# A change to a kernel

A Trainium2 kernel in raw Bass. Each change is traced through the code before it is run; then its result is given, and at the end why.

## The inputs

From the reference program:

~~~python
kernel_name = 'mk_gnn_resnorm_d1_gnn_r8_10d2af'
~~~

The reference program's inputs, by name, type and shape:

~~~text
x: float32 [6250, 256]
src: int32 [206250]
dst: int32 [206250]
edge_attr_16: float32 [206250, 16]
edge_attr_4: float32 [206250, 4]
L0_gnn_W_up0: float32 [64, 64]
L0_gnn_W_up1: float32 [64, 64]
L0_gnn_M1: float32 [16, 64]
L0_gnn_M2: float32 [64, 64]
L0_gnn_M3: float32 [64, 64]
L0_gnn_M4: float32 [64, 256]
L0_gnn_W_lin0: float32 [64, 64]
L0_gnn_W_lin1: float32 [64, 64]
L0_gnn_Wsc0: float32 [64, 64]
L0_gnn_Wsc1: float32 [64, 64]
L0_gnn_Wc0: float32 [64, 5]
L0_gnn_Wc1: float32 [64, 4]
L0_gnn_WB0: float32 [64, 64]
L0_gnn_WB1: float32 [64, 64]
L0_gnn_gamma0: float32 [64]
L0_gnn_beta0: float32 [64]
L0_gnn_gamma1: float32 [64]
~~~

## The kernel

This version passes the check below. Parts that the changes do not touch are left out, as marked.

~~~python
from contextlib import ExitStack
import concourse.bass as bass
from concourse import mybir
P = 128
C = 64
COMP = 4
F = COMP * C
R = 16
N = 6250
E = 206250
G = 4
U = 4
W = 32
SETCOLS = G // 2 * P
PAIRCOLS = 2 * SETCOLS
# ... lines 16 to 21 stand in the diff
CH = 200
CHUNKS = HALF // CH
UPT = 5
XRING = 4
OUTRING = 3
UPCHUNKS = NODES // (UPT * P)
NTILES = HALF // P
RING = 5
# ... lines 30 to 36 stand in the diff
f32 = mybir.dt.float32
f32r = mybir.dt.float32r
i32 = mybir.dt.int32
u32 = mybir.dt.uint32
ALU = mybir.AluOpType
ACT = mybir.ActivationFunctionType
# ... lines 43 to 54 stand in the diff
     (2, 3, 0), (3, 3, 1), (2, 2, 2), (3, 2, 3)),
)
STARTS = SCHEDULE[0][:4]
STOPS = SCHEDULE[1][-4:]
def build(nc, x_pairs, x_sets, src, dst, sh, rbf, w, out):
    up_table = nc.dram_tensor("up_table", (NODES, F), f32, kind="Internal").ap()
    with ExitStack() as whole:
        def sb(name, shape, dt=f32, ctx=whole):
            return ctx.enter_context(nc.sbuf_tensor(name, shape, dt))
        def sem(name):
            return whole.enter_context(nc.semaphore(name))
        wts = sb("wts", [P, 11, P])
        m1d = sb("m1d", [2 * R, P])
        m4 = sb("m4", [P, F])
        wc0 = sb("wc0", [P, 5])
        wc1 = sb("wc1", [P, 4])
        gamma0 = sb("gamma0", [P, 1])
        beta0 = sb("beta0", [P, 1])
        gamma1 = sb("gamma1", [P, 1])
        ident = sb("ident", [P, P])
        pair = sb("pair", [P, P])
        eps = sb("eps", [P, 1])
        fold = sb("fold", [P, W])
        acc = sb("acc", [P, 2, ACCW])
        x_all = sb("x_all", [P, COMP, HALF])
        with ExitStack() as edges:
            src_all = sb("src_all", [P, TILES], u32, edges)
            rel = sb("rel", [P, TILES], f32, edges)
            sh_all = sb("sh_all", [P, TILES, COMP], f32, edges)
            start_row = sb("start_row", [1, GROUPS], i32, edges)
            passes = sb("passes", [1, 1], i32, edges)
            columns = sb("columns", [P, W], f32, edges)
            rbf_first = sb("rbf_first", [2 * R, 2, PAIRCOLS], f32, edges)
            sh_loaded = sem("sh_loaded")
            prepare(nc, w, x_pairs, src, dst, sh, rbf, rbf_first, wts, m1d, m4, wc0, wc1, gamma0, beta0, gamma1, ident, pair,
                    fold, eps, acc, up_table, src_all, rel, sh_all, start_row, passes, columns, sh_loaded, sem)
            edge_phase(nc, edges, rbf, rbf_first, x_sets, x_all, up_table, m1d, m4, wts, fold, acc, src_all, rel, sh_all,
                       start_row, passes, columns, sh_loaded, sem)
        with ExitStack() as nodes:
            node_phase(nc, nodes, x_all, wts, wc0, wc1, gamma0, beta0, gamma1, ident, pair, eps, acc, out, sem)
def prepare(nc, w, x_pairs, src, dst, sh, rbf, rbf_first, wts, m1d, m4, wc0, wc1, gamma0, beta0, gamma1, ident, pair, fold, eps,
            acc, up_table, src_all, rel, sh_all, start_row, passes, columns, sh_loaded, sem):
# ... lines 97 to 107 left out
    moved = sem("up_moved")
# ... lines 109 to 112 left out
    blocks = GROUPS // TBLOCK
    lo, hi = slice(0, C), slice(C, 2 * C)
    LOWEST, SPREAD, HIGHEST = 2, 4, 8
    with ExitStack() as ctx:
        def sb(name, shape, dt=f32):
            return ctx.enter_context(nc.sbuf_tensor(name, shape, dt))
        xin = sb("xin", [P, XRING, 2, UPT * P])
        up_out = sb("up_out", [P, OUTRING, UPT, F])
        dst_i = sb("dst_i", [P, TILES], i32)
        iota_i = sb("iota_i", [P, W], i32)
        low = sb("low", [P, GROUPS])
        low_t = sb("low_t", [TBLOCK, blocks])
        low_b = sb("low_b", [TBLOCK, blocks, P])
        start = sb("start", [P, GROUPS])
# ... lines 127 to 129 left out
        up_ps = ctx.enter_context(nc.psum_tensor("up_ps", [P, 2, UPT + 1, F], f32))
        window_ps = ctx.enter_context(nc.psum_tensor("window_ps", [P, 2, 512], f32))
        rows = up_table.rearrange("(p n) f -> p n f", p=P)
        block = ctx.enter_context(nc.Block())
        @block.sync
        def _(sp):
            def load(c):
                if c >= XRING:
                    sp.wait_ge(product, c - XRING + 1)
                sp.dma_start(xin[:, c % XRING], x_pairs[:, c]).then_inc(x_loaded[c % XRING], 16)
            sp.wait_ge(up_cleared, 1)
            for tile, a, b in ((UP_A, "W_up0", "W_up1"), (UP_B, "W_up1", "W_up1")):
                sp.dma_start(wts[lo, tile, lo], w[a]).then_inc(up_weights, 16)
                sp.dma_start(wts[hi, tile, hi], w[b]).then_inc(up_weights, 16)
            load(0)
            sp.dma_start(dst_i[:, :], dst).then_inc(dst_loaded, 16)
            for c in range(1, UPCHUNKS):
                load(c)
            sp.dma_start(src_all[:, :], src).then_inc(src_loaded, 16)
            for g in range(2):
                sp.dma_start(rbf_first[:, g, :], rbf[g]).then_inc(src_loaded, 16)
            sp.wait_ge(src_loaded, 48)
        @block.tensor
        def _(pe):
            def multiply(c):
                pe.wait_ge(x_loaded[c % XRING], c // XRING * 16 + 16)
                if c >= 2:
                    pe.wait_ge(moved, c - 1)
                for t in range(UPT):
                    nc.tensor.matmul(up_ps[:, c % 2, t, 0:P], xin[:, c % XRING, 0, t * P:(t + 1) * P],
                                     wts[:, UP_A, :], start=True, stop=True)
                    last = nc.tensor.matmul(up_ps[:, c % 2, t, P:2 * P], xin[:, c % XRING, 1, t * P:(t + 1) * P],
                                            wts[:, UP_B, :], start=True, stop=True)
                last.then_inc(product, 1)
# ... lines 164 to 168 left out
            for k in range(blocks):
                last = nc.tensor.transpose(window_ps[0:TBLOCK, 0, k * P:(k + 1) * P],
                                           low[:, k * TBLOCK:(k + 1) * TBLOCK], ident[:, :])
            last.then_inc(transposed, 1)
# ... lines 173 to 175 left out
            for k in range(blocks):
                last = nc.tensor.matmul(window_ps[:, 1, k * TBLOCK:(k + 1) * TBLOCK], low_b[:, k, :],
                                        ident[0:TBLOCK, 0:TBLOCK], start=True, stop=True)
            last.then_inc(transposed, 1)
            for c in range(4, UPCHUNKS):
# ... lines 181 to 184 left out
        def _(act):
            for c in range(UPCHUNKS):
# ... lines 187 to 189 left out
                nc.scalar.activation(up_out[:, c % OUTRING], up_ps[:, c % 2, 0:UPT, :], ACT.Identity).then_inc(moved, 1)
                act.wait_ge(moved, c + 1)
                act.dma_start(rows[:, c * UPT:(c + 1) * UPT, :], up_out[:, c % OUTRING]).then_inc(stored[c % OUTRING], 16)
            act.dma_start(sh_all[:, :, :], sh).then_inc(sh_loaded, 16)
            for b in range(OUTRING):
                act.wait_ge(stored[b], 16 * -(-(UPCHUNKS - b) // OUTRING))
        @block.gpsimd
        def _(pool):
            nc.gpsimd.iota(iota_i[:, :], pattern=[[1, W]], base=0, channel_multiplier=0).then_inc(iota_made, 1)
            nc.gpsimd.memset(ident[:, :], 0.0).then_inc(zeroed, 1)
            nc.gpsimd.memset(pair[:, :], 0.0).then_inc(zeroed, 1)
# ... lines 201 to 209 left out
            for r in range(2):
                put(m1d[r * R:(r + 1) * R, r * C:(r + 1) * C], w["M1"])
            for tile, name in ((M2D, "M2"), (M3D, "M3"), (WB0D, "WB0"), (WB1D, "WB1"), (SC0D, "Wsc0"),
                               (SC1D, "Wsc1")):
                put(wts[lo, tile, lo], w[name])
                put(wts[hi, tile, hi], w[name])
            put(wts[lo, LIN0_LO, lo], w["W_lin0"])
            put(wts[lo, LIN1_LO, lo], w["W_lin1"])
            put(wts[hi, LIN1_HI, lo], w["W_lin1"])
# ... lines 219 to 223 left out
            for n, shift in enumerate((0, C, -C)):
                nc.gpsimd.affine_select(out=pair[:, :], in_=pair[:, :], compare_op=ALU.not_equal, fill=1.0,
                                        base=shift, pattern=[[-1, P]], channel_multiplier=1).then_inc(made, 1)
                pool.wait_ge(made, n + 2)
            for n in range(P // W):
                nc.gpsimd.affine_select(out=fold[:, :], in_=fold[:, :], compare_op=ALU.not_equal, fill=1.0,
                                        base=-W * n, pattern=[[-1, W]], channel_multiplier=1).then_inc(made, 1)
                pool.wait_ge(made, n + 5)
        @block.vector
        def _(dve):
            count = [0]
            def step(ins):
                count[0] += 1
                ins.then_inc(done, 1)
                dve.wait_ge(done, count[0])
            nc.vector.memset(wts[:, UP_A:UP_B + 1, :], 0.0).then_inc(up_cleared, 1)
            nc.vector.memset(wts[:, UP_B + 1:, :], 0.0).then_inc(cleared, 1)
            nc.vector.memset(m1d[:, :], 0.0).then_inc(cleared, 1)
# ... lines 242 to 246 left out
            step(nc.vector.tensor_reduce(low[:, :], rel[:, :].rearrange("p (g t) -> p g t", t=G), X, ALU.min))
            assert count[0] == LOWEST
            dve.wait_ge(transposed, 1)
            step(nc.vector.tensor_reduce(low_t[:, :],
                                         window_ps[0:TBLOCK, 0, :].rearrange("g (k p) -> g k p", p=P), X, ALU.min))
            step(nc.vector.tensor_copy(low_b[:, :, :], low_t[:, :].unsqueeze(2).broadcast_to([TBLOCK, blocks, P])))
            assert count[0] == SPREAD
            nc.vector.memset(acc[:, :, :], 0.0)
            dve.wait_ge(transposed, 2)
            step(nc.vector.tensor_copy(start[:, :], window_ps[:, 1, 0:GROUPS]))
            step(nc.vector.tensor_copy(start_row[:, :], start[0:1, :]))
            rel3 = rel[:, :].rearrange("p (g t) -> p g t", t=G)
            step(nc.vector.tensor_tensor(rel3, rel3, start[:, :].unsqueeze(2).broadcast_to([P, GROUPS, G]),
                                         ALU.subtract))
            step(nc.vector.tensor_reduce(high[:, :], rel[:, :], X, ALU.max))
            assert count[0] == HIGHEST
            dve.wait_ge(weights, 16 * 29)
            nc.vector.tensor_scalar(m4[:, 3 * C:4 * C], m4[:, 3 * C:4 * C], 3.0 ** -0.5, None,
                                    ALU.mult).then_inc(scaled, 1)
            dve.wait_ge(transposed, 3)
            step(nc.vector.tensor_reduce(high_1[:, :], window_ps[0:1, 0, 0:P], X, ALU.max))
            step(nc.vector.tensor_copy(high_i[:, 0:1], high_1[:, :]))
# ... lines 269 to 279 stand in the diff
    xg = sb("xg", [P, U, G, F])
# ... lines 281 to 291 stand in the diff
    gathered = [sem(f"gathered{b}") for b in range(U)]
    idx_staged = sem("idx_staged")
    gather_gate = sem("gather_gate")
    tile_gate = sem("tile_gate")
    x_all_loaded = sem("x_all_loaded")
    mlp_product = sem("mlp_product")
    mlp_active = sem("mlp_active")
    radial_ready = sem("radial_ready")
    columns_made = sem("columns_made")
    onehot_made = sem("onehot_made")
    shot_made = sem("shot_made")
    prod_ready = sem("prod_ready")
    summed = sem("summed")
    moved = sem("moved")
    folded = sem("folded")
    added = sem("added")
    per_pass = [*rbf_loaded, x_all_loaded, idx_staged, gather_gate, tile_gate, mlp_product, mlp_active, radial_ready, columns_made,
                onehot_made, shot_made, prod_ready, summed, moved, folded, added]
    n_passes = nc.values_load(passes[0:1, 0:1], min_val=1, max_val=N // W + 1)
    with nc.Fori(0, n_passes) as k:
        earlier = k * (16 * G * (GROUPS // U))
# ... lines 313 to 415 stand in the diff
                    nc.vector.tensor_tensor(
# ... lines 417 to 428 stand in the diff
                        o[:, :, 0:5:4, :], rad[:, :, 0:2 * C].rearrange("p t (s c) -> p t s c", c=C),
                        rows[:, :, 0:C].unsqueeze(2).broadcast_to([P, G, 2, C]), ALU.mult)
                    nc.vector.tensor_tensor(
                        o[:, :, 1:4, :], rad[:, :, 2 * C:3 * C].unsqueeze(2).broadcast_to([P, G, 3, C]),
                        vector_rows, ALU.mult)
# ... lines 434 to 504 stand in the diff
                            else:
                                o = o.rearrange("n (s c) -> n s c", c=C)[:, 0:harmonic + 1:harmonic, :]
                                terms = terms[:, 4 + harmonic:3:-harmonic, :]
                            last = nc.tensor.matmul(o, shot[:, b, tile, harmonic, :], terms,
# ... lines 509 to 554 stand in the diff
            @block.vector
            def _(dve):
                nc.vector.tensor_scalar(rel[:, :], rel[:, :], float(-W), None, ALU.add)
                nc.vector.tensor_scalar(start_row[:, :], start_row[:, :], float(W), float(N), ALU.add, ALU.min)
def node_phase(nc, ctx, x_all, wts, wc0, wc1, gamma0, beta0, gamma1, ident, pair, eps, acc, out, sem):
    def sb(name, shape, dt=f32):
        return ctx.enter_context(nc.sbuf_tensor(name, shape, dt))
    o_all = sb("o_all", [P, COMP, HALF])
    sums = sb("sums", [P, 2, CHUNKS])
    tot = sb("tot", [P, 4])
    stat = sb("stat", [P, 12])
    dense_phase(nc, wts, wc0, wc1, x_all, o_all, sums, acc, sem)
    norm_scales(nc, gamma0, beta0, gamma1, pair, eps, o_all, sums, tot, stat, sem)
    finish(nc, x_all, o_all, stat, ident, eps, out, sem)
def dense_phase(nc, wts, wc0, wc1, x_all, o_all, sums, acc, sem):
    a_ready = sem("a_ready")
    squares = sem("squares")
    lines = sem("lines")
    poly = sem("poly")
# ... lines 574 to 576 left out
    with ExitStack() as ctx:
        def sb(name, shape):
            return ctx.enter_context(nc.sbuf_tensor(name, shape, f32))
        sq = sb("sq", [P, 2, COMP, CH])
        line = sb("line", [P, 2, 2, CH])
        vv = sb("vv", [P, 2, CH])
        q = sb("q", [P, 2, 2, CH])
        basis = sb("basis", [P, 2, COMP, CH])
        junk = sb("junk", [P, 2, 3, CH])
        a_ps = ctx.enter_context(nc.psum_tensor("a_ps", [P, 2, COMP, 256], f32))
        o_ps = ctx.enter_context(nc.psum_tensor("o_ps", [P, 2, COMP, 256], f32))
        block = ctx.enter_context(nc.Block())
        @block.tensor
        def _(pe):
            def linear(i, b):
                j = i * 2 + b
                if not first(j, 2):
                    pe.wait_ge(b_ready, j - 1)
                for k in range(COMP):
                    wide = (LIN0_LO, LIN1_HI, LIN1_LO, LIN1_HI)[k]
                    for s in range(2):
                        node = j * CH + s * HALF
                        last = nc.tensor.matmul(a_ps[s * C:(s + 1) * C, b, k, 0:CH], wts[:, wide, 0:C],
                                                acc[:, k // 2, node:node + CH], start=True, stop=True)
                last.then_inc(a_ready, 1)
            def outputs(i, b):
                j = i * 2 + b
                if not first(j, 2):
                    pe.wait_ge(o_moved, j - 1)
                pe.wait_ge(b_ready, j + 1)
                for k in range(COMP):
                    nc.tensor.matmul(o_ps[:, b, k, 0:CH], wts[:, SC1D if k else SC0D, :],
                                     x_all[:, k, bass.ds(j * CH, CH)], start=True, stop=False)
                    last = nc.tensor.matmul(o_ps[:, b, k, 0:CH], wts[:, WB1D if k else WB0D, :],
                                            basis[:, b, k, :], start=False, stop=True)
                last.then_inc(o_ready, 1)
            for b in range(2):
                linear(0, b)
            for i in range(CHUNKS // 2):
                for b in range(2):
                    if i < CHUNKS // 2 - 1:
# ... lines 618 to 620 left out
        def _(act):
            def read(i, b):
                j = i * 2 + b
                act.wait_ge(a_ready, j + 1)
                if not first(j, 2):
                    act.wait_ge(b_ready, j - 1)
                nc.scalar.activation(sq[:, b], a_ps[:, b, :, 0:CH], ACT.Square).then_inc(squares, 1)
                for n, wc in enumerate((wc0, wc1)):
                    last = nc.scalar.activation(line[:, b, n, :], a_ps[:, b, 0, 0:CH], ACT.Identity,
                                                bias=wc[:, 0:1], scale=wc[:, 1:2])
                last.then_inc(lines, 1)
            def move(i, b):
                j = i * 2 + b
                act.wait_ge(o_ready, j + 1)
                nc.scalar.activation(o_all[:, 0, bass.ds(j * CH, CH)], o_ps[:, b, 0, 0:CH], ACT.Identity,
                                     accum_out=sums[:, 0, bass.ds(j, 1)])
                nc.scalar.activation(o_all[:, 1:COMP, bass.ds(j * CH, CH)], o_ps[:, b, 1:COMP, 0:CH], ACT.Identity)
                if not first(j, 2):
                    act.wait_ge(o_moved, j - 1)
                nc.scalar.activation(junk[:, b], o_ps[:, b, 1:COMP, 0:CH], ACT.Square,
                                     accum_out=sums[:, 1, bass.ds(j, 1)]).then_inc(o_moved, 1)
            def step(i):
                for b in range(2):
                    read(i, b)
                    move(i - 1, b)
# ... lines 646 to 648 left out
            with act.Fori(2, CHUNKS // 2) as i:
                step(i)
            for b in range(2):
                move(CHUNKS // 2 - 1, b)
        @block.vector
        def _(dve):
            def step(i, b):
                j = i * 2 + b
                dve.wait_ge(squares, j + 1)
                nc.vector.tensor_tensor(vv[:, b], sq[:, b, 1], sq[:, b, 2], ALU.add).then_inc(poly, 1)
                dve.wait_ge(lines, j + 1)
                nc.vector.scalar_tensor_tensor(q[:, b, 0], sq[:, b, 0], wc0[:, 3:4], line[:, b, 0], ALU.mult, ALU.add)
                dve.wait_ge(poly, j * 5 + 1)
                nc.vector.tensor_tensor(vv[:, b], vv[:, b], sq[:, b, 3], ALU.add)
                nc.vector.scalar_tensor_tensor(q[:, b, 1], sq[:, b, 0], wc1[:, 2:3], line[:, b, 1], ALU.mult, ALU.add)\
                  .then_inc(poly, 1)
                dve.wait_ge(poly, j * 5 + 2)
                nc.vector.scalar_tensor_tensor(q[:, b, 0], vv[:, b], wc0[:, 4:5], q[:, b, 0], ALU.mult, ALU.add)\
                  .then_inc(poly, 1)
                nc.vector.scalar_tensor_tensor(q[:, b, 1], vv[:, b], wc1[:, 3:4], q[:, b, 1], ALU.mult, ALU.add)\
                  .then_inc(poly, 1)
                dve.wait_ge(poly, j * 5 + 3)
                nc.vector.tensor_tensor(q[:, b, 0], a_ps[:, b, 0, 0:CH], q[:, b, 0], ALU.mult).then_inc(poly, 1)
                dve.wait_ge(poly, j * 5 + 4)
                if not first(j, 2):
                    dve.wait_ge(o_ready, j - 1)
                nc.vector.tensor_tensor(basis[:, b, 1:COMP, :], a_ps[:, b, 1:COMP, 0:CH],
                                        q[:, b, 1].unsqueeze(1).broadcast_to([P, 3, CH]), ALU.mult)
                dve.wait_ge(poly, j * 5 + 5)
                nc.vector.scalar_tensor_tensor(basis[:, b, 0, :], vv[:, b], wc0[:, 2:3], q[:, b, 0], ALU.mult, ALU.add)\
                  .then_inc(b_ready, 1)
# ... lines 680 to 685 left out
def norm_scales(nc, gamma0, beta0, gamma1, pair, eps, o_all, sums, tot, stat, sem):
# ... lines 687 to 689 left out
    with ExitStack() as ctx:
# ... lines 691 to 695 left out
        def _(dve):
            count = [0]
            def step(ins):
                count[0] += 1
                ins.then_inc(dve_step, 1)
                dve.wait_ge(dve_step, count[0])
# ... lines 702 to 715 left out
        def _(pe):
            pe.wait_ge(dve_step, 2)
            nc.tensor.matmul(ps[:, 0:2], pair[:, :], part[:, 0:2], start=True, stop=True).then_inc(pe_step, 1)
            pe.wait_ge(act_step, 2)
            pe.wait_ge(dve_step, 4)
            nc.tensor.matmul(ps[:, 2:3], pair[:, :], part[:, 2:3], start=True, stop=True).then_inc(pe_step, 1)
# ... lines 722 to 730 left out
def finish(nc, x_all, o_all, stat, ident, eps, out, sem):
# ... lines 732 to 744 left out
    with ExitStack() as ctx:
        y = ctx.enter_context(nc.sbuf_tensor("y", [P, RING, COMP, P], f32))
        st = ctx.enter_context(nc.sbuf_tensor("st", [P, RING, 2, 6], f32))
        mv = ctx.enter_context(nc.sbuf_tensor("mv", [P, RING, 2, 2], f32))
# ... lines 749 to 751 left out
        res = ctx.enter_context(nc.sbuf_tensor("res", [P, RING, 2, F], f32))
        y_ps = ctx.enter_context(nc.psum_tensor("y_ps", [P, RING, 2, F], f32))
        block = ctx.enter_context(nc.Block())
        @block.vector
        def _(dve):
            def vectors(i, b):
# ... lines 758 to 761 left out
                nc.vector.scalar_tensor_tensor(y[:, b, 1:COMP, :], o_all[:, 1:COMP, cols],
                                               stat[:, SCALE1:SCALE1 + 1], x_all[:, 1:COMP, cols],
                                               ALU.mult, ALU.add).then_inc(y1_made, 1)
            def statistics(i, b):
                dve.wait_ge(y_turned, i * RING + b + 1)
                for s in range(2):
                    last = nc.vector.bn_stats(st[:, b, s, :], y_ps[:, b, s, :])
                last.then_inc(ln_stats, 1)
            def moments(i, b):
                dve.wait_ge(ln_stats, i * RING + b + 1)
                dve.sem_inc(ln_gate, 1)
                for s in range(2):
                    last = nc.vector.bn_aggr(mv[:, b, s, :], st[:, b, s, :])
                last.then_inc(ln_moments, 1)
# ... lines 776 to 782 left out
            def step(i, b, ahead=True):
                statistics(i, b)
                if not first(i * RING + b):
                    inverses(*step_at(i, b, -1, RING))
                if ahead:
                    vectors(*step_at(i, b, 2, RING))
                if not first(i * RING + b):
                    shifts(*step_at(i, b, -1, RING))
                moments(i, b)
# ... lines 792 to 803 left out
        def _(pool):
            def scalars(i, b):
                g = i * RING + b
                pool.wait_ge(y0_scaled, g + 1)
                nc.gpsimd.tensor_tensor(y[:, b, 0, :], y[:, b, 0, :], x_all[:, 0, bass.ds(g * P, P)],
                                        ALU.add).then_inc(y0_made, 1)
# ... lines 810 to 815 left out
        def _(act):
# ... lines 817 to 826 left out
            def results(i, b):
# ... lines 828 to 831 left out
                for s in range(2):
                    last = nc.scalar.activation(res[:, b, s, :], y_ps[:, b, s, :], ACT.Identity,
                                                bias=shift[:, b, s:s + 1], scale=rstd[:, b, s:s + 1])
                last.then_inc(res_made, 1)
            def step(i, b, ahead=True):
                if ahead:
                    scale(*step_at(i, b, 3, RING))
                square_root(i, b)
                if not first(i * RING + b):
                    results(*step_at(i, b, -1, RING))
# ... lines 842 to 852 left out
        def _(pe):
            def step(i, b):
                g = i * RING + b
                pe.wait_ge(y0_made, g + 1)
                pe.wait_ge(y1_made, g + 1)
                if not first(g, RING):
                    pe.wait_ge(res_made, g - RING + 1)
                vector = y_ps[:, b, :, C:F].rearrange("p s (c k) -> p k s c", k=3)
                for k in range(COMP):
                    last = nc.tensor.transpose(vector[:, k - 1] if k else y_ps[:, b, :, 0:C], y[:, b, k, :],
                                               ident[:, :])
                last.then_inc(y_turned, 1)
# ... lines 865 to 870 left out
        def _(sp):
            def store(i, b, rows=(P, P)):
                g = i * RING + b
                sp.wait_ge(res_made, g + 1)
# ... lines 875 to 884 left out
            for b in range(RING):
                sp.wait_ge(stored[b], 32 * last_i + (32 if last_i * RING + b <= LAST_FULL else 16))
# ... lines 887 to 920 left out
~~~

## The check

Each version is built for the chip and then run in the instruction-level simulator with its race detector on. The run must end, and the outputs must be finite and agree with the reference within bounds. A version can fail by a data race, a semaphore race, a deadlock, NaN or inf, wrong values, a read of memory that it has not written, or a refusal by the build. The simulator fills memory that was never written with NaN and refuses most reads of bytes that still belong to an earlier tile. The race detector takes semaphore waits and drains, with what follows from them, as order. Queue order serves between TensorE's matmuls and transposes, except in the row-tile case below; on another engine it does not order a compute instruction's write after an earlier compute instruction's read, whatever the distance. It also counts as data races, when nothing orders them, two engines on one PSUM bank and 32-partition quadrant, reads included; two matmuls from different row tiles of one tiling mode into one bank and quadrant; and two Pool instructions in which different Q7 cores both read or both write the same 16 partitions, the cores being counted from each operand's start partition. A wait on an engine's compute instruction covers its earlier compute instructions. Most reads of SBUF or PSUM bytes last written under another tensor's name are refused, padding included.

## Change 1, to the kernel above

~~~diff
--- before.py
+++ after.py
@@ -16,6 +16,8 @@
 GROUPS = -(-E // (U * G * P)) * U
 USED = -(-E // (G * P))
 LAST_I = GROUPS // U - 1
+PAIRS = GROUPS // 2
+AHEAD = 6
 TILES = GROUPS * G
 HALF = -(-N // (2 * P)) * P
 NODES = 2 * HALF
@@ -30,7 +32,7 @@
 ACCW = NODES + W
 EPS = 1e-5
 TBLOCK = 101
-assert USED - LAST_I * U == 3 and HALF % CH == 0 and NTILES % RING == 0 and CHUNKS % 2 == 0 and UPCHUNKS % 2 == 0 and GROUPS % TBLOCK == 0
+assert USED - LAST_I * U == 3 and U == 4 and HALF % CH == 0 and NTILES % RING == 0 and CHUNKS % 2 == 0 and UPCHUNKS % 2 == 0 and GROUPS % TBLOCK == 0
 LAST_FULL = (N - HALF) // P
 LAST_ROWS = N - HALF - LAST_FULL * P
 UP_A, UP_B, M2D, M3D, WB0D, WB1D, SC0D, SC1D, LIN0_LO, LIN1_LO, LIN1_HI = range(11)
@@ -43,12 +45,8 @@
 X = mybir.AxisListType.X
 def first(step, count=1):
     return isinstance(step, int) and step < count
-def following(i, b, count=1):
-    return (i, b + count) if b + count < U else (i + 1, b + count - U)
 def step_at(i, b, d, unroll):
     return i + (b + d) // unroll, (b + d) % unroll
-def preceding(i, b, count=1):
-    return (i, b - count) if b >= count else (i - 1, b - count + U)
 SCHEDULE = (
     ((0, 0, 0), (1, 0, 1), (0, 1, 2), (1, 1, 3), (0, 2, 2), (1, 2, 3), (0, 3, 2), (1, 3, 3)),
     ((2, 0, 0), (3, 0, 1), (2, 1, 2), (3, 1, 3),
@@ -269,11 +267,27 @@
             step(nc.vector.tensor_scalar(high_i[:, 1:2], high_i[:, 0:1], W.bit_length() - 1, None,
                                          ALU.arith_shift_right))
             step(nc.vector.tensor_scalar(passes[:, :], high_i[:, 1:2], 1.0, None, ALU.add))
+FIRST_LAYERS = ((0, 0), (1, 0), (2, 0), (0, 1), (1, 1), (0, 2))
+assert len(FIRST_LAYERS) == AHEAD
+def to_come(w, count):
+    return not isinstance(w, int) or w + count < PAIRS
+def exists(pair, r):
+    return not isinstance(pair, int) or pair * 2 + r < USED
+def last_group(g):
+    return isinstance(g, int) and g == USED - 1
+def run(engine, wave):
+    for w in range(4):
+        wave(*divmod(w, 2))
+    with engine.Fori(2, LAST_I - 1) as i:
+        for q in range(2):
+            wave(i, q)
+    for w in range(PAIRS - 4, PAIRS + 2):
+        wave(*divmod(w, 2))
 def edge_phase(nc, ctx, rbf, rbf_first, x_sets, x_all, up_table, m1d, m4, wts, fold, acc, src_all, rel, sh_all, start_row,
                passes, columns, sh_loaded, sem):
     def sb(name, shape, dt=f32):
         return ctx.enter_context(nc.sbuf_tensor(name, shape, dt))
-    idx = sb("idx", [P, U, G], u32)
+    idx = sb("idx", [P, 2, 2 * G], u32)
     rbf_t = sb("rbf_t", [2 * R, 2, PAIRCOLS])
     hid = sb("hid", [P, 2, PAIRCOLS])
     r3 = sb("r3", [P, 2, PAIRCOLS])
@@ -281,11 +295,11 @@
     prod = sb("prod", [P, 2, G, 8, C])
     shot = sb("shot", [P, U, G, COMP, W])
     quarters = sb("quarters", [P, 2, F])
-    mlp_ps = ctx.enter_context(nc.psum_tensor("mlp_ps", [P, PAIRCOLS], f32))
+    mlp_ps = ctx.enter_context(nc.psum_tensor("mlp_ps", [P, 2, PAIRCOLS], f32))
     radial_ps = ctx.enter_context(nc.psum_tensor("radial_ps", [P, 2, G, F], f32))
-    sum_ps = ctx.enter_context(nc.psum_tensor("sum_ps", [P, 512], f32))
+    sum_ps = ctx.enter_context(nc.psum_tensor("sum_ps", [P, 2, F], f32))
     shared_ps = ctx.enter_context(nc.psum_tensor("shared_ps", [P, 512], f32))
-    folded_ps = shared_ps[:, 0:2 * W].rearrange("p (h w) -> p h w", h=2)
+    folded_ps = shared_ps[:, 0:4 * W].rearrange("p (r h w) -> p r h w", r=2, h=2)
     onehot_ps = shared_ps[:, P:P + G * W].rearrange("p (t w) -> p t w", t=G)
     columns_ps = shared_ps[:, 2 * P:2 * P + W]
     rbf_loaded = [sem(f"rbf_loaded{q}") for q in range(2)]
@@ -313,103 +327,95 @@
         with nc.Block() as block:
             @block.sync
             def _(sp):
-                def load(i, q):
-                    if not first(i, 2):
-                        sp.wait_ge(mlp_product, (i - 1) * 6 + q * 3 + 1)
-                    sp.dma_start(rbf_t[:, q, :], rbf[bass.ds(i * 2 + q, 1), :, :].rearrange("a r c -> r (a c)"))\
-                      .then_inc(rbf_loaded[q], 16)
-                for q in range(2):
-                    load(1, q)
+                def load(p, ring):
+                    if not first(p, 4):
+                        sp.wait_ge(mlp_product, p * 3 - 6)
+                    sp.dma_start(rbf_t[:, ring, :], rbf[bass.ds(p, 1), :, :].rearrange("a r c -> r (a c)"))\
+                      .then_inc(rbf_loaded[ring], 16)
+                def loads(i):
+                    for q in range(2):
+                        load(i * 2 + q, q)
+                loads(1)
                 cuts = [2 + (LAST_I - 1) * k // (COMP + 1) for k in range(COMP + 2)]
                 with sp.Fori(cuts[0], cuts[1]) as i:
-                    for q in range(2):
-                        load(i, q)
+                    loads(i)
                 for k in range(COMP):
                     sp.dma_start(x_all[:, k, :], x_sets[:, k, :]).then_inc(x_all_loaded, 16)
                     with sp.Fori(cuts[k + 1], cuts[k + 2]) as i:
-                        for q in range(2):
-                            load(i, q)
+                        loads(i)
                 sp.wait_ge(x_all_loaded, 16 * COMP)
             @block.scalar
             def _(act):
-                def stage(i, b):
-                    nc.scalar.copy(idx[:, b, :], src_all[:, bass.ds((i * U + b) * G, G)]).then_inc(idx_staged, 1)
-                def restage(i, b):
-                    act.wait_ge(gathered[b], earlier + (i + 1) * (16 * G))
-                    stage(i + 1, b)
-                def hidden(i, q, layer):
-                    act.wait_ge(mlp_product, i * 6 + q * 3 + layer + 1)
-                    o = hid[:, layer] if layer < 2 else r3[:, q]
-                    nc.scalar.activation(o, mlp_ps[:, :], ACT.Silu).then_inc(mlp_active, 1)
-                def move(i, b):
-                    g = i * U + b
-                    act.wait_ge(summed, g + 1)
+                def stage(p, ring):
+                    nc.scalar.copy(idx[:, ring, :], src_all[:, bass.ds(p * (2 * G), 2 * G)]).then_inc(idx_staged, 1)
+                def hidden(n, bank, layer, pair=None, ring=None):
+                    act.wait_ge(mlp_product, n + 1)
+                    if layer == 2 and not first(pair, 2):
+                        act.wait_ge(radial_ready, pair * 2 - 2)
+                    o = hid[:, layer] if layer < 2 else r3[:, ring]
+                    nc.scalar.activation(o, mlp_ps[:, bank, :], ACT.Silu).then_inc(mlp_active, 1)
+                def move(g, ring):
+                    act.wait_ge(summed, g + 1 if ring or last_group(g) else g + 2)
                     if not first(g, 2):
                         act.wait_ge(folded, g - 1)
-                    nc.scalar.activation(quarters[:, b % 2, :], sum_ps[:, 0:F], ACT.Identity)\
-                      .then_inc(moved, 1)
-                def step(i, q, to_hide=True, to_stage=True):
-                    g = i * U + 2 * q
-                    ahead = (i, 1) if q == 0 else (i + 1, 0)
-                    if to_hide:
-                        hidden(*ahead, 0)
-                    if not first(g) and (to_stage or q == 0):
-                        back_i, back_b = preceding(i, 2 * q)
-                        if not (isinstance(back_i, int) and (back_i + 1) * U + back_b >= USED):
-                            restage(back_i, back_b)
-                    if to_hide:
-                        hidden(*ahead, 1)
-                    if not first(g):
-                        move(*preceding(i, 2 * q))
-                    if to_hide:
-                        hidden(*ahead, 2)
-                    if to_stage:
-                        restage(i, 2 * q)
-                    move(i, 2 * q)
-                for b in range(U):
-                    stage(0, b)
-                for layer in range(3):
-                    hidden(0, 0, layer)
-                for q in range(2):
-                    step(0, q)
-                with act.Fori(1, LAST_I) as i:
-                    for q in range(2):
-                        step(i, q)
-                step(LAST_I, 0, to_stage=False)
-                step(LAST_I, 1, to_hide=False, to_stage=False)
+                    nc.scalar.activation(quarters[:, ring, :], sum_ps[:, ring, :], ACT.Identity).then_inc(moved, 1)
+                def wave(i, q):
+                    w = i * 2 + q
+                    n = w * 3 + AHEAD
+                    if not first(w, 2):
+                        for r in range(2):
+                            if exists(w - 2, r):
+                                move((w - 2) * 2 + r, r)
+                    if to_come(w, 1):
+                        hidden(n, 3 * q % 2, 2, w + 1, (q + 1) % 2)
+                    if to_come(w, 2):
+                        hidden(n + 1, (3 * q + 1) % 2, 1)
+                    if not first(w) and to_come(w, 1):
+                        for r in range(2):
+                            act.wait_ge(gathered[(2 * q - 2 + r) % U],
+                                        earlier + ((i + 1) if q else i) * (16 * G))
+                        stage(w + 1, (q + 1) % 2)
+                    if to_come(w, 3):
+                        hidden(n + 2, 3 * q % 2, 0)
+                for p in range(2):
+                    stage(p, p)
+                for n, (layer, pair) in enumerate(FIRST_LAYERS):
+                    hidden(n, n % 2, layer, pair, pair % 2)
+                run(act, wave)
             @block.gpsimd
             def _(pool):
-                def gather(b):
-                    for t in range(G):
-                        nc.gpsimd.indirect_dma_start(
-                            out=xg[:, b, t, :], out_offset=None, in_=up_table[:, :],
-                            in_offset=bass.IndirectOffsetOnAxis(ap=idx[:, b, t:t + 1], axis=0))\
-                          .then_inc(gathered[b], 16)
-                def regather(i, b):
-                    pool.wait_ge(prod_ready, i * U + b - U + 1)
-                    pool.wait_ge(idx_staged, i * U + b + 1)
+                def gather(p, q):
+                    if not first(p, 2):
+                        pool.wait_ge(prod_ready, p * 2 - 2)
+                    if not first(p, 2):
+                        pool.wait_ge(summed, p * 2 - 2)
+                    pool.wait_ge(idx_staged, p + 1)
                     pool.sem_inc(gather_gate, 1)
-                    gather(b)
-                for b in range(U):
-                    pool.wait_ge(idx_staged, b + 1)
-                    gather(b)
+                    for r in range(2):
+                        if exists(p, r):
+                            for t in range(G):
+                                nc.gpsimd.indirect_dma_start(
+                                    out=xg[:, 2 * q + r, t, :], out_offset=None, in_=up_table[:, :],
+                                    in_offset=bass.IndirectOffsetOnAxis(
+                                        ap=idx[:, q, r * G + t:r * G + t + 1], axis=0))\
+                                  .then_inc(gathered[2 * q + r], 16)
+                for q in range(2):
+                    gather(q, q)
                 with pool.Fori(1, LAST_I) as i:
-                    for b in range(U):
-                        regather(i, b)
-                for b in range(USED - LAST_I * U):
-                    regather(LAST_I, b)
+                    for q in range(2):
+                        gather(i * 2 + q, q)
+                for q in range(2):
+                    gather(LAST_I * 2 + q, q)
             @block.vector
             def _(dve):
-                def onehots(i, b):
-                    g = i * U + b
+                def onehots(g):
                     if not first(g):
                         dve.wait_ge(shot_made, g)
                     nc.vector.tensor_tensor(
                         onehot_ps, columns_ps.unsqueeze(1).broadcast_to([P, G, W]),
                         rel[:, bass.ds(g * G, G)].unsqueeze(2).broadcast_to([P, G, W]), ALU.is_equal)\
                       .then_inc(onehot_made, 1)
-                def harmonics(i, b):
-                    g = i * U + b
+                def harmonics(g, b):
                     dve.wait_ge(onehot_made, g + 1)
                     if not first(g, U):
                         dve.wait_ge(summed, g - U + 1)
@@ -417,12 +423,11 @@
                         shot[:, b, :, :, :], onehot_ps.unsqueeze(2).broadcast_to([P, G, COMP, W]),
                         sh_all[:, bass.ds(g * G, G), :].unsqueeze(3).broadcast_to([P, G, COMP, W]), ALU.mult)\
                       .then_inc(shot_made, 1)
-                def products(i, b):
-                    g = i * U + b
+                def products(g, b, round):
                     if not first(g, 2):
                         dve.wait_ge(summed, g - 1)
                     dve.wait_ge(radial_ready, g + 1)
-                    dve.wait_ge(gathered[b], earlier + (i + 1) * (16 * G))
+                    dve.wait_ge(gathered[b], earlier + round * (16 * G))
                     rad, rows, o = radial_ps[:, b % 2], xg[:, b], prod[:, b % 2]
                     vector_rows = rows[:, :, C:F].rearrange("p t (s c) -> p t s c", c=C)
                     nc.vector.tensor_tensor(
@@ -434,71 +439,67 @@
                     nc.vector.tensor_tensor(
                         o[:, :, 5:8, :], rad[:, :, 3 * C:F].unsqueeze(2).broadcast_to([P, G, 3, C]),
                         vector_rows, ALU.mult).then_inc(prod_ready, 1)
-                def add(i, b):
-                    g = i * U + b
+                def add(g, ring):
                     start = dve.value_load(start_row[0:1, bass.ds(g, 1)], min_val=0, max_val=N)
-                    dve.wait_ge(folded, g + 1)
+                    dve.wait_ge(folded, g + 1 if ring or last_group(g) else g + 2)
                     if not first(g):
                         dve.wait_ge(added, g)
                     window = acc[:, :, bass.ds(start, W)]
-                    nc.vector.tensor_tensor(window, folded_ps, window, ALU.add).then_inc(added, 1)
-                def step(i, b, ahead=True):
-                    if not first(i * U + b, 2):
-                        add(*preceding(i, b, 2))
-                    if ahead:
-                        onehots(*following(i, b))
-                        harmonics(*following(i, b))
-                    products(i, b)
+                    nc.vector.tensor_tensor(window, folded_ps[:, ring], window, ALU.add).then_inc(added, 1)
+                def wave(i, q):
+                    w = i * 2 + q
+                    for r in range(2):
+                        if not first(w) and exists(w - 1, r):
+                            products(w * 2 - 2 + r, (2 * q - 2 + r) % U, (i + 1) if q else i)
+                    for r in range(2):
+                        if not first(w, 2) and exists(w - 2, r):
+                            add((w - 2) * 2 + r, r)
+                    for r in range(2):
+                        if exists(w, r):
+                            onehots(w * 2 + r)
+                            harmonics(w * 2 + r, 2 * q + r)
                 nc.vector.tensor_copy(columns_ps, columns[:, :]).then_inc(columns_made, 1)
                 dve.wait_ge(sh_loaded, 16)
                 dve.wait_ge(columns_made, 1)
-                onehots(0, 0)
-                harmonics(0, 0)
-                for b in range(U):
-                    step(0, b)
-                with dve.Fori(1, LAST_I) as i:
-                    for b in range(U):
-                        step(i, b)
-                for b in range(USED - LAST_I * U):
-                    step(LAST_I, b, ahead=LAST_I * U + b + 1 < USED)
-                for g in range(USED - 2, USED):
-                    add(LAST_I, g - LAST_I * U)
+                run(dve, wave)
             @block.tensor
             def _(pe):
                 lo, hi = slice(0, C), slice(C, 2 * C)
                 halves = (lo, hi)
-                def layer(i, q, n):
-                    if n == 0:
-                        if not first(i):
-                            pe.wait_ge(rbf_loaded[q], i * 16)
-                        if not (first(i) and q == 0):
-                            pe.wait_ge(mlp_active, i * 6 + q * 3)
-                        pe.sem_inc(tile_gate, 1)
-                        data = (rbf_first if first(i) else rbf_t)[:, q, :]
-                        last = nc.tensor.matmul(mlp_ps[:, :], m1d[:, :], data, start=True, stop=True)
-                    else:
-                        pe.wait_ge(mlp_active, i * 6 + q * 3 + n)
-                        last = nc.tensor.matmul(mlp_ps[:, :], wts[:, M2D + n - 1, :], hid[:, n - 1, :], start=True, stop=True)
-                    last.then_inc(mlp_product, 1)
-                def radial(i, b):
-                    g = i * U + b
-                    q, r = divmod(b, 2)
-                    pe.wait_ge(mlp_active, i * 6 + q * 3 + 3)
+                def first_layer(n, bank, pair, ring, round):
+                    if not first(pair, 2):
+                        pe.wait_ge(rbf_loaded[ring], round * 16)
+                    if not first(n, 2):
+                        pe.wait_ge(mlp_active, n - 1)
+                    pe.sem_inc(tile_gate, 1)
+                    data = (rbf_first if first(pair, 2) else rbf_t)[:, ring, :]
+                    nc.tensor.matmul(mlp_ps[:, bank, :], m1d[:, :], data, start=True, stop=True).then_inc(mlp_product, 1)
+                def later_layer(n, bank, layer, active):
+                    pe.wait_ge(mlp_active, active)
+                    nc.tensor.matmul(mlp_ps[:, bank, :], wts[:, M2D + layer - 1, :], hid[:, layer - 1, :],
+                                     start=True, stop=True).then_inc(mlp_product, 1)
+                def radial(w, q, r):
+                    g = w * 2 + r
+                    if r == 0:
+                        pe.wait_ge(mlp_active, FIRST_LAYERS.index((2, 0)) + 1 if first(w) else w * 3 + AHEAD - 2)
                     if not first(g, 2):
                         pe.wait_ge(prod_ready, g - 1)
                     pe.sem_inc(tile_gate, 1)
                     for n in range(2):
                         for c in range(2):
-                            last = nc.tensor.matmul(radial_ps[:, b % 2, 2 * c + n, :],
+                            last = nc.tensor.matmul(radial_ps[:, r, 2 * c + n, :],
                                                     r3[halves[c], q, r * SETCOLS + n * P:r * SETCOLS + (n + 1) * P], m4[halves[c], :],
                                                     start=True, stop=True)
                     last.then_inc(radial_ready, 1)
-                def segment_sum(i, b):
-                    g = i * U + b
+                def segment_sum(g, b):
                     pe.wait_ge(prod_ready, g + 1)
+                    if not first(g, 2):
+                        pe.wait_ge(moved, g - 1 if b % 2 else g)
+                    pe.wait_ge(shot_made, g + 1)
+                    pe.sem_inc(tile_gate, 1)
                     for part in range(2):
                         for tile, harmonic, quarter in SCHEDULE[part]:
-                            o = sum_ps[quarter * W:(quarter + 1) * W, 0:F]
+                            o = sum_ps[quarter * W:(quarter + 1) * W, b % 2, :]
                             terms = prod[:, b % 2, tile]
                             if harmonic == 0:
                                 terms = terms[:, 0:4, :]
@@ -509,46 +510,40 @@
                                                     start=(tile, harmonic, quarter) in STARTS,
                                                     stop=(tile, harmonic, quarter) in STOPS, skip_group_check=True)
                     last.then_inc(summed, 1)
-                def folding(i, b):
-                    g = i * U + b
+                def folding(g, ring):
                     pe.wait_ge(moved, g + 1)
-                    if isinstance(g, int) and g + 2 >= USED:
-                        pe.wait_ge(added, g)
+                    if isinstance(g, int) and g + 4 >= USED:
+                        pe.wait_ge(shot_made, USED)
+                        pe.wait_ge(added, g - ring)
                     else:
-                        pe.wait_ge(shot_made, g + 3)
+                        pe.wait_ge(shot_made, g + 4 - ring)
                     for h in range(2):
-                        last = nc.tensor.matmul(folded_ps[:, h, :], quarters[:, b % 2, h * P:(h + 1) * P],
+                        last = nc.tensor.matmul(folded_ps[:, ring, h, :], quarters[:, ring, h * P:(h + 1) * P],
                                                 fold[:, :], start=True, stop=True)
                     last.then_inc(folded, 1)
-                def step(i, q, ahead=True, odd=True):
-                    b = 2 * q
-                    g = i * U + b
-                    next_pair = (i, 1) if q == 0 else (i + 1, 0)
-                    if ahead:
-                        layer(*next_pair, 0)
-                    radial(i, b)
-                    if ahead:
-                        layer(*next_pair, 1)
-                    if not first(g):
-                        folding(*preceding(i, b, 2))
-                        segment_sum(*preceding(i, b))
-                    if ahead:
-                        layer(*next_pair, 2)
-                    if odd:
-                        radial(i, b + 1)
-                    if not first(g):
-                        folding(*preceding(i, b))
-                    segment_sum(i, b)
-                for n in range(3):
-                    layer(0, 0, n)
-                for q in range(2):
-                    step(0, q)
-                with pe.Fori(1, LAST_I) as i:
-                    for q in range(2):
-                        step(i, q)
-                step(LAST_I, 0)
-                step(LAST_I, 1, ahead=False, odd=False)
-                folding(LAST_I, 2)
+                def wave(i, q):
+                    w = i * 2 + q
+                    n = w * 3 + AHEAD
+                    if to_come(w, 1):
+                        later_layer(n, 3 * q % 2, 2, n - 1)
+                    if to_come(w, 2):
+                        later_layer(n + 1, (3 * q + 1) % 2, 1, n)
+                    for r in range(2):
+                        if not first(w, 2) and exists(w - 2, r):
+                            folding((w - 2) * 2 + r, r)
+                    if to_come(w, 3):
+                        first_layer(n + 2, 3 * q % 2, w + 3, (q + 1) % 2, i + 1 + q)
+                    for r in range(2):
+                        if not first(w) and exists(w - 1, r):
+                            segment_sum(w * 2 - 2 + r, (2 * q - 2 + r) % U)
+                        if exists(w, r):
+                            radial(w, q, r)
+                for n, (layer, pair) in enumerate(FIRST_LAYERS):
+                    if layer == 0:
+                        first_layer(n, n % 2, pair, pair % 2, pair // 2)
+                    else:
+                        later_layer(n, n % 2, layer, n)
+                run(pe, wave)
         for s in [*per_pass]:
             nc.gpsimd.sem_clear(s)
         with nc.Block() as block:
~~~

### Trace

1. Diff, hunk by hunk.
 - Constants: `PAIRS`, `AHEAD = 6`, and an assert gaining `U == 4`.
 - Helpers `following` and `preceding` go. `FIRST_LAYERS`, `to_come`, `exists`, `last_group` and `run` arrive.
 - `idx` becomes [P, 2, 8]; `mlp_ps` gets two slots; `sum_ps` is [P, 2, F]; `folded_ps` gets a ring of two in `shared_ps`.
 - SP: `load(p, ring)` with a new `mlp_product` threshold.
 - ACT: `stage` by pair, `hidden` with an index, `move` by ring, `wave`.
 - Pool: `gather` by pair, waits on `prod_ready`, `summed` and `idx_staged`.
 - DVE: `products` one wave late, `add` two waves late, then `onehots` and `harmonics`.
 - PE: `first_layer`, `later_layer`, `radial`, `segment_sum` and `folding` with new waits, and `wave`.

2. Numbers. E = 206250. GROUPS = ceil(206250/2048)*4 = 404, USED = ceil(206250/512) = 403, LAST_I = 100, PAIRS = 202. 403 - 400 = 3 satisfies the assert. `run` issues waves 0..3, then `Fori(2, 99)` gives waves 4..197, then `range(198, 204)` gives 198..203 with Python integers. No wave is skipped.

3. Space. PSUM: `mlp_ps` 2 x 512 fp32 = 2 banks, `radial_ps` 2048 fp32 = 4, `sum_ps` 512 fp32 = 1, `shared_ps` 1. The total is 8 of 8 banks, which fits. In `shared_ps`, folded takes columns 0..127, onehot 128..255, columns 256..287: disjoint. `idx` keeps its 16 words per partition.

4. MLP chain. In wave w, n = 3w+6 is layer 2 of pair w+1, n+1 is layer 1 of w+2, n+2 is layer 0 of w+3. Does layer 2 see its `hid[1]`? That was index 3(w-1)+7 = 3w+4, so a count of 3w+5 = n-1 is needed, which is the `active` given. Layer 1 needs index 3w+5, count n: given. Bank n%2 equals `3*q % 2`, and its previous user n-2 is released by count n-1, waited for in all three calls. The prologue waits 1, 2, 2, 4, 4 for n = 1..5, which is enough for each. `radial(w)` waits 3w+4, exactly layer 2 of pair w (index 3w+3); for w = 0 it waits 3. The r3 overwrite for pair w+1 waits `radial_ready` 2w, covering groups to 2w-1. Correct.

5. RBF ring. Pair p overwrites pair p-2, whose first layer has index 3p-7; `p * 3 - 6` is that count. For p = 4: pair 2 is index 5, wait 6. Rounds: pair w+3 is 2i+3 (round i+1) for q = 0 and 2i+4 (round i+2) for q = 1, matching `i + 1 + q`. Every read is covered.

6. Gather ring. Pair p waits `prod_ready` 2p-2, releasing groups to 2p-3 in `xg`. `stage(w+1)` waits on pair w-1's slots: q = 0 uses slots 2, 3 at round i; q = 1 uses slots 0, 1 at round i+1. Each DMA wait is the full multiple of 64 for that slot's round. `earlier` counts 101 rounds per pass while slot 3 gets 100; that is also so in the passing loops (1 + 99), so it is not introduced by the diff.

7. The `sum_ps` bank holds both rings. Can ACT read while PE writes? The even move waits for `g + 2` sums, so both are done. An even `segment_sum` waits `moved >= g`, all earlier moves; the odd one waits g-1, and the even ring's move cannot have begun. The Trainium skill's PSUM page says `first_mm` clears bits over the bank and quadrant, not data. Ring 1's start comes after ring 0's sums are complete, so ring 0's values survive. No fault here.

8. `radial_ps`: the two halves c = 0, 1 use indices 0..1 and 2..3, separate banks, so different row tiles do not meet. The slot is released by `prod_ready >= g-1`. Safe.

9. Shared bank, steady state. In wave w, PE folds groups 2w-4 and 2w-3, waiting `shot_made` = g+4-ring = 2w for both, which DVE reaches in wave w-1. DVE's even add waits `folded >= g+2` = 2w-2, so both folds are done before it reads. Its onehots follow, and the next folds wait for 2w+2. Wave 2: folds 0 and 1 wait `shot_made >= 4`, supplied by DVE wave 1. A middle wave, 100: folds 196, 197 wait 200, supplied by wave 99. This handoff neither races nor blocks.

10. Shared bank, tail. The branch is `if isinstance(g, int) and g + 4 >= USED:` with `pe.wait_ge(shot_made, USED)`. Which g meets it first? In wave 201, g = 398 gives 402 >= 403, false, so it waits `shot_made >= 402`. g = 399 gives 403 >= 403, true, so it waits `shot_made >= 403` and `added >= 398`.

11. Who makes the 403rd `shot_made`? Group 402 is 2*201+0, so `harmonics(402, ...)` is in DVE wave 201. Waves 0..200 make 402. Within DVE wave 201 the order is `products(400)`, `products(401)`, `add(398, 0)`, `add(399, 1)`, then `onehots(402)` and `harmonics(402)`.

12. What does `add(398, 0)` wait for? Ring is 0 and `last_group(398)` is false, so `folded >= 400`. `folded` rises by one per fold; 400 requires `folding(399, 1)`. PE `folding(399)` waits for `shot_made` 403, whose producer stands behind `add(398)` on DVE. `shot_made` stays at 402 and `folded` at 399.

13. Does anything break the cycle? `shot_made` is incremented only by `harmonics`, `folded` only by `folding`, and both engines take their waits in program order. The semaphores are cleared only after the block. `exists(199, 1)` is 399 < 403, so neither instruction is dropped. The cycle holds on every schedule, in the first pass.

14. Later waves are never reached. Wave 202 would wait 403 with `added >= 400`, which would be satisfiable had wave 201 finished. The fault is confined to g = 399, the odd member of its pair, while 398 takes the other branch.

15. Weighing: steps 4 to 9 leave no race or unwritten read before wave 201. PE and DVE are forecast to wait on each other there for ever, PE at `shot_made >= 403` and DVE at `folded >= 400`; the run is expected to end in a deadlock.

Verdict before the run: it deadlocks (chance of passing: 3 in 100).

### Result

The version deadlocked.

~~~text
DeadlockException: Deadlock detected!
simulate(): machine quiescent with 5 timeline(s) still parked — deadlock:
  Core 0: PE waits for ACT, ACT waits for PE.
  The program has branches, so an instruction said to be still to come may never run.
  Core 0: PE is stuck at I-2274 (EventSemaphore, just before kernel.py:521): moved (Sem140) is 398 and must be >= 399. ACT I-621 (Activation, kernel.py:361) adds 1 on each pass of its loop, and ACT is stuck in that loop at I-800; 18 more instructions would add to it.
  Core 0: ACT is stuck at I-800 (EventSemaphore, just before kernel.py:356): mlp_product (Sem132) is 606 and must be >= 607. PE I-1637 (Matmult, kernel.py:476) adds 1 on each pass of its loop, and PE is stuck in that loop at I-2274; 29 more instructions would add to it.
  Core 0: PL is stuck at I-982 (EventSemaphore, just before kernel.py:397): idx_staged (Sem128) is 201 and must be >= 202. ACT I-586 (TensorCopy, kernel.py:350) adds 1 on each pass of its loop, and ACT is stuck in that loop at I-800; 9 more instructions would add to it.
  Core 0: DVE is stuck at I-1553 (EventSemaphore, just before kernel.py:448): folded (Sem141) is 398 and must be >= 400. PE I-1736 (Matmult, kernel.py:521) adds 1 on each pass of its loop, and PE is stuck in that loop at I-2274; 18 more instructions would add to it.
  Core 0: SP is stuck at I-2376 (EventSemaphore): barrier_Pool_Activation_PE_DVE_SP_release (Sem97) is 0 and must be >= 1. PL I-2379 (EventSemaphore, just before kernel.py:548) would add 4, but comes 12 instructions after I-982, where PL is stuck; 4 more instructions would add to it.
~~~

## Trying a fix

ACT is stuck at `mlp_product` 606, needing 607. There are 202 * 3 = 606 products. Wave 199 drops its first layer because `to_come(199, 3)` is false, yet `n = w * 3 + AHEAD` gives 606 in wave 200, where the last product has index 605. ACT never reaches `move(398)`, so PE stays at `moved` 398 against 399, and Pool and DVE wait behind them. `radial(201)` has the same slip: it wants `mlp_active` 607 of 606. ACT's index and that wait need the true count; PE's own `n - 1` = 605 is already right and must not drop. The cycle of steps 10 to 13 lies just behind: group 399 must take the steady branch, so the tail test has to begin at 400.

~~~diff
--- before.py
+++ after.py
@@ -368,5 +368,5 @@
                                 move((w - 2) * 2 + r, r)
                     if to_come(w, 1):
-                        hidden(n, 3 * q % 2, 2, w + 1, (q + 1) % 2)
+                        hidden(n if to_come(w, 2) else n - 1, 3 * q % 2, 2, w + 1, (q + 1) % 2)
                     if to_come(w, 2):
                         hidden(n + 1, (3 * q + 1) % 2, 1)
@@ -482,5 +482,6 @@
                     g = w * 2 + r
                     if r == 0:
-                        pe.wait_ge(mlp_active, FIRST_LAYERS.index((2, 0)) + 1 if first(w) else w * 3 + AHEAD - 2)
+                        pe.wait_ge(mlp_active, FIRST_LAYERS.index((2, 0)) + 1 if first(w)
+                                   else w * 3 + AHEAD - 2 if to_come(w, 1) else PAIRS * 3)
                     if not first(g, 2):
                         pe.wait_ge(prod_ready, g - 1)
@@ -513,5 +514,5 @@
                 def folding(g, ring):
                     pe.wait_ge(moved, g + 1)
-                    if isinstance(g, int) and g + 4 >= USED:
+                    if isinstance(g, int) and g + 3 >= USED:
                         pe.wait_ge(shot_made, USED)
                         pe.wait_ge(added, g - ring)
~~~

ACT's last hidden layer now waits for 606, `radial(201)` for `mlp_active` 606, and `folding(399)` for `shot_made` 402, which DVE wave 200 supplies. Folds 400 and 401 then wait for 403 and `added` 400, fold 402 for `added` 402; each is reachable. Bank 0 serves both of the last two products, but `mlp_active` 605 separates them. The remaining risk is a race report that the deadlock hid. Chance of passing: 85 in 100.

The patched version passed the check.

The run confirms the three hunks together; none was run alone, so the cycle at group 399 and the wait in `radial(201)` rest on the code. The patched version was not run on a chip. The patch cures the fault, keeps the two-slot pipeline and adds no wait. It leaves the last product's nominal `n` one too high on PE. Using 605 for `n` in wave 200 on both engines would also do in place of the first hunk, if PE's wait stays at 605; the bank is computed from `q` and needs no change. That variant was not run.

## Why change 1 failed

The rule comes from the code: a wait above the sum of all increments is never met. Before the change each layer's count was `i * 6 + q * 3 + layer + 1`, taken from its own pair, so a skipped stage could not shift it. A chip would hang too, since the Trainium skill's page on debugging hangs names unsatisfiable semaphore waits as a cause.

The trace in hindsight. The deadlock was forecast from a cause that the run did not reach; step 4 passed over the reported one.

Step 4: "n = 3w+6 is layer 2 of pair w+1" fails at w = 200 (index 605); "`radial(w)` waits 3w+4, exactly layer 2 of pair w" fails at w = 201 (607, not 606). Step 12: "`folded` at 399"; in the run it is 398. Step 14: "confined to g = 399"; the layer count fails too. Step 15: "PE at `shot_made >= 403`"; PE stops at `moved >= 399`, and ACT is already stuck in wave 200.

The cycle of steps 10 to 13 stands in the code, but the run stopped before it. The patched version lacks it: `folding(399)` waits for 402.

To carry over. When a software pipeline computes semaphore thresholds as a fixed number of increments per wave, recount them in every wave from the first that skips a stage, and compare the largest threshold with the total ever produced.
